# A change to a kernel

A Trainium2 kernel in raw Bass. Each change is traced through the code before it is run; then its result is given, and at the end why.

## The inputs

From the reference program:

~~~python
kernel_name = 'mk_vit_tower_cls_d1_tok_img512_r4_966690'
~~~

The reference program's inputs, by name, type and shape:

~~~text
x: float32 [8, 3, 224, 224]
cls_tok: float32 [1, 1, 128]
L0_tok_W: float32 [128, 48]
L0_tok_b: float32 [128]
L0_tok_cls: float32 [1, 1, 128]
L0_attn_Wqkv: float32 [384, 128]
L0_attn_bqkv: float32 [384]
L0_attn_Wproj: float32 [128, 128]
L0_attn_bproj: float32 [128]
L0_ffn_Wg: float32 [128, 16]
L0_ffn_bg: float32 [16]
L0_ffn_We: float32 [16, 128, 128]
L0_ffn_be: float32 [16, 128]
~~~

## The kernel

This version passes the check below.

~~~python
from contextlib import ExitStack
import concourse.bass as bass
from concourse import mybir
F32 = mybir.dt.float32
BF16 = mybir.dt.bfloat16
U32 = mybir.dt.uint32
ALU = mybir.AluOpType
ACT = mybir.ActivationFunctionType
AX = mybir.AxisListType
ds = bass.ds
B = 8
IMG, PATCH = 224, 4
GRID = IMG // PATCH
NP_ = GRID * GRID
N = NP_ + 2
C = 128
FEAT = 3 * PATCH * PATCH
HEADS, HD = 8, 16
GH = B * HEADS
EXPERTS = 16
P = 128
NT = -(-N // P)
LAST = N - P * (NT - 1)
GROUPS = [(g, min(4, NT - 4 * g)) for g in range(-(-NT // 4))]
NG = len(GROUPS)
EPS = 1e-5
SCALE = HD ** -0.5
THETA = 10000.0
CW = 448
NC = N // CW
CHUNKS = [(c * CW, CW if c < NC - 1 else N - CW * (NC - 1)) for c in range(NC)]
CMAX = CHUNKS[-1][1]
UNITS = [(0, 512, 2, 256), (1024, 512, 2, 256), (N - 1092, 364, 3, 273)]
NU = len(UNITS)
UMAX = 1092
OFF = [0, 256, 512]
OW = 512 + 273
UPH = NU * NT
UPI = UPH * HEADS
A_KINDS = ["embed", "turn", "value", "query", "key"]
A_PIECES = [(kind, i) for kind in A_KINDS for i in range(NG)]
NA = len(A_PIECES)
C_PIECES = ([("project", i) for i in range(NG)] + [("turn", i) for i in range(NG)] +
            [("route", 0), ("gate", 0)] + [("expert", i) for i in range(NG)])
NCP = len(C_PIECES)
A_AT = {h: dict(zip((2, 5, 8, 11, 14, 17, 20), range(NG * h, NG * h + NG))) for h in range(5)}
C_AT = {5: dict(zip((5, 8, 11, 14, 17, 20, 22), range(0, NG))),
        6: dict(zip((2, 5, 8, 11, 14, 17, 20, 22), range(NG, 2 * NG + 1))),
        7: dict(zip((3, 7, 9, 12, 14, 17, 20, 22), range(2 * NG + 1, NCP)))}
MAXIMA_AT = (5, 1)
NMAX = 7
WMAX = 449
MAX_AT = [min(c * (WMAX - 1), N - WMAX) for c in range(NMAX)]
AGG_STEPS = 16
C_STEPS = AGG_STEPS + 2 + 1 + NG + 2 + 2
MPI = HEADS * NT * NMAX
Q_ROWS = [0, 1, 2, 0, 1, 0]
K_ROWS = [0, 0, 0, 1, 1, 2]
PAIRS = len(Q_ROWS)
KR = PAIRS * HD
SHIFT_ROWS = 2
KS = KR + SHIFT_ROWS
NSH = NT * P
LOADS = 2 * PAIRS + 1
SAFE = 60.0
def wait_apart(engine, sem, count, passed):
    engine.wait_ge(sem, count)
    engine.sem_inc(passed, 1)
def rows_of(t):
    return LAST if t == NT - 1 else P
def vit_tower(nc, io, out):
    def dram(name, shape, dt=F32):
        return nc.dram_tensor(name, shape, dt, kind="Internal").ap()
    qk_s = dram("qk_scratch", (B, 2, 3, C, N), BF16)
    h_s = dram("h_scratch", (B, P, NT, C))
    v_s = dram("v_scratch", (B, P, HEADS, NT, HD))
    o_s = dram("o_scratch", (GH, P, OW))
    shift_s = dram("shift_scratch", (GH, SHIFT_ROWS, NSH), BF16)
    o_img = o_s.rearrange("(b h) (j i d) w -> b h j i d w", b=B, j=4, i=2)
    def following(b, k=1):
        return nc.s_assert_within(b + k, k, B - 1, skip_runtime_bounds_check_because="the If around it sees to it")
    def previous(b):
        return nc.s_assert_within(b - 1, 0, B - 2, skip_runtime_bounds_check_because="the If around it sees to it")
    ctx = ExitStack()
    with ctx:
        def sb(name, shape, dt=F32):
            return ctx.enter_context(nc.sbuf_tensor(name, shape, dt))
        def sem(name):
            return ctx.enter_context(nc.semaphore(name))
        WE = sb("WE", [3 + FEAT, C])
        WQK = sb("WQK", [C, 2, C])
        BQK = sb("BQK", [C, 2])
        WV = sb("WV", [C, C])
        BV = sb("BV", [P, C])
        COS = sb("COS", [C, N])
        SIN = sb("SIN", [C, N])
        ident = sb("ident", [P, P])
        WP = sb("WP", [C, C])
        BP = sb("BP", [P, C])
        WG = sb("WG", [C, EXPERTS])
        BG = sb("BG", [1, EXPERTS])
        ones = sb("ones", [1, P])
        WROW = sb("WROW", [C, 2, C])
        HSUM = sb("HSUM", [C, HEADS])
        sq = sb("sq", [C, C])
        ss = sb("ss", [C, 2])
        nrm = sb("nrm", [C, 2])
        ab = sb("ab", [C, 2])
        bound = sb("bound", [C, 4])
        hq = sb("hq", [1, 3 * HEADS])
        flag = sb("flag", [1, 1], U32)
        DX = sb("DX", [C, N])
        XS, DEN = DX[0:3 + FEAT, :], DX
        H = sb("H", [P, NT, C])
        XN = sb("XN", [P, NT, C])
        XNT = sb("XNT", [C, N])
        VRES = sb("VRES", [P, NT * C])
        V = VRES[:, :].rearrange("p (h t d) -> p h t d", h=HEADS, d=HD)
        H1 = VRES[:, :].rearrange("p (t c) -> p t c", c=C)
        KQM = VRES[:, :].bitcast(BF16)
        KM, QM = KQM[0:KR, 0:N], KQM[0:KR, N:2 * N]
        PARTS = sb("PARTS", [C, 2 * 3 * N], BF16)
        NUM = PARTS[:, 0:2 * N].bitcast(F32)
        def part(side, p, s, w):
            at = (3 * side + p) * N + s
            return PARTS[:, at:at + w]
        STATS = sb("STATS", [P, NT, 6])
        MV = sb("MV", [P, NT, 2])
        RSTD = sb("RSTD", [P, NT])
        NEWT = sb("NEWT", [P, NT])
        QB = sb("QB", [C, CMAX])
        QSH = sb("QSH", [C, CMAX])
        QF = sb("QF", [C, CMAX])
        RF = sb("RF", [C, CMAX])
        MXC = sb("MXC", [P, NMAX])
        MX = sb("MX", [P, NT])
        NM = sb("NM", [P, NT])
        NHL = sb("NHL", [P, SHIFT_ROWS, NT], BF16)
        part_sum = sb("part_sum", [C, NG])
        mean = sb("mean", [C, 1])
        logits = sb("logits", [1, EXPERTS])
        top = sb("top", [1, 8])
        topi = sb("topi", [1, 8], U32)
        negm = sb("negm", [1, 1])
        ex = sb("ex", [1, EXPERTS])
        den = sb("den", [1, 1])
        gate = sb("gate", [1, 1])
        gcol = sb("gcol", [P, 1])
        gb = sb("gb", [P, C])
        WS = sb("WS", [C, C])
        BS = sb("BS", [1, C])
        KA = [sb(f"KA{i}", [KS, N], BF16) for i in range(2)]
        QA = [sb(f"QA{i}", [KS, N], BF16) for i in range(2)]
        VH = [sb(f"VH{i}", [P, NT, HD]) for i in range(2)]
        VST = [sb(f"VST{i}", [P, 2 * HD]) for i in range(2)]
        E = [sb(f"E{u}", [P, UMAX]) for u in range(NU)]
        OB = [sb(f"OB{i}", [P, OW]) for i in range(2)]
        S = [ctx.enter_context(nc.psum_tensor(f"S{i}", [P, 3, 512], F32)) for i in range(2)]
        PO = [ctx.enter_context(nc.psum_tensor(f"PO{i}", [P, 512], F32)) for i in range(2)]
        weights_in = sem("weights_in")
        consts = sem("consts")
        zeros_ready = sem("zeros_ready")
        shift_zeroed = sem("shift_zeroed")
        bound_step = sem("bound_step")
        exp_loaded = sem("exp_loaded")
        passed = sem("passed")
        pixels_in = sem("pixels_in")
        a_issued = sem("a_issued")
        a_drained = sem("a_drained")
        a_chain = sem("a_chain")
        xn_ready = sem("xn_ready")
        parts_ready = sem("parts_ready")
        h_stored = sem("h_stored")
        v_stored = sem("v_stored")
        qk_stored = sem("qk_stored")
        m_loaded = sem("m_loaded")
        m_scored = sem("m_scored")
        m_reduced = sem("m_reduced")
        m_chain = sem("m_chain")
        m_split = sem("m_split")
        m_stored = sem("m_stored")
        qk_in = [sem(f"qk_in{i}") for i in range(2)]
        v_in = [sem(f"v_in{i}") for i in range(2)]
        scores = sem("scores")
        probs = sem("probs")
        used = sem("used")
        v_staged = sem("v_staged")
        o_out = [sem(f"o_out{i}") for i in range(2)]
        o_stored = [sem(f"o_stored{i}") for i in range(2)]
        num_in = sem("num_in")
        h_in = sem("h_in")
        c_issued = sem("c_issued")
        c_drained = sem("c_drained")
        c_chain = sem("c_chain")
        attn_ready = sem("attn_ready")
        xn2_ready = sem("xn2_ready")
        routed = sem("routed")
        ex_done = sem("ex_done")
        expert_in = sem("expert_in")
        out_stored = sem("out_stored")
        block = ctx.enter_context(nc.Block())
        @block.sync
        def _(sp):
            for s, v in ((scores, 1), (used, 4), (v_staged, 1), (o_out[0], 1), (o_out[1], 1), (o_stored[0], 16),
                         (o_stored[1], 16), (attn_ready, 1), (out_stored, 64), (m_reduced, 1), (m_stored, 32),
                         (num_in, 24 * 16), (h_in, 16), (c_issued, NCP), (c_drained, NCP), (c_chain, C_STEPS),
                         (xn2_ready, NG), (routed, 4), (ex_done, 1), (expert_in, 32)):
                sp.sem_inc(s, v)
            def load_pixels(a):
                sp.dma_start(XS[0:3, :], io["indicators"]).then_inc(pixels_in, 16)
                sp.dma_start(XS[3:3 + FEAT, :], io["pixels"][a]).then_inc(pixels_in, 16)
            load_pixels(0)
            for dst, src in ((WE[:], io["w_embed"]), (ident[:], io["ident"]), (WROW[:], io["w_row"]),
                             (BQK[:], io["b_qk"]), (HSUM[:], io["head_sum"]), (WV[:], io["w_v"]),
                             (BV[:], io["b_v"].partition_broadcast(P)), (WQK[:], io["w_qk"]),
                             (COS[:], io["cos"]), (SIN[:], io["sin"]), (WP[:], io["w_proj"]),
                             (BP[:], io["b_proj"].partition_broadcast(P)), (WG[:], io["w_gate"]),
                             (BG[:], io["b_gate"].partition_broadcast(1))):
                sp.dma_start(dst, src).then_inc(weights_in, 16)
            sp.wait_ge(zeros_ready, 1)
            sp.dma_start(shift_s.rearrange("g r n -> (g r n)").rearrange("(p f) -> p f", p=P),
                         KQM[:, 0:GH * SHIFT_ROWS * NSH // P]).then_inc(shift_zeroed, 16)
            sp.wait_ge(bound_step, 10)
            needed = sp.value_load(flag[0:1, 0:1], min_val=0, max_val=1)
            def store_h(a):
                sp.wait_ge(a_drained, NA * a + NG)
                sp.dma_start(h_s[a], H[:]).then_inc(h_stored, 16)
            def store_v(a):
                sp.wait_ge(a_drained, NA * a + 3 * NG)
                sp.dma_start(v_s[a], V).then_inc(v_stored, 16)
            def store_parts(a, side):
                sp.wait_ge(parts_ready, 2 * a + side + 1)
                for p in range(3):
                    sp.dma_start(qk_s[a, side, p], part(side, p, 0, N)).then_inc(qk_stored, 16)
            def rows(a, head, side, p):
                return qk_s[a, side, p, ds(head * HD, HD), :]
            def find_maxima(a):
                sp.wait_ge(qk_stored, 96 * a + 96)
                sp.wait_ge(v_stored, 16 * a + 16)
                wait_apart(sp, shift_zeroed, 16, passed)
                with sp.Fori(0, HEADS) as head:
                    sp.wait_ge(m_reduced, MPI * a + NT * NMAX * head + 1)
                    for i in range(PAIRS):
                        sp.dma_start(QM[i * HD:(i + 1) * HD, :], rows(a, head, 0, Q_ROWS[i])).then_inc(m_loaded, 16)
                        sp.dma_start(KM[i * HD:(i + 1) * HD, :], rows(a, head, 1, K_ROWS[i])).then_inc(m_loaded, 16)
                    sp.wait_ge(m_split, HEADS * a + head + 1)
                    with nc.allow_non_contiguous_dma(reason="a column of maxima becomes a row"):
                        for r in range(SHIFT_ROWS):
                            sp.dma_start(shift_s[ds(HEADS * a + head, 1), r, :].rearrange("g (t p) -> p (g t)", p=P),
                                         NHL[:, r, :]).then_inc(m_stored, 16)
                wait_apart(sp, m_stored, 32 * HEADS * a + 32 * HEADS + 32, passed)
            def load_head(a, head, par):
                for i in range(PAIRS):
                    sp.dma_start(QA[par][i * HD:(i + 1) * HD, :],
                                 qk_s[a, 0, Q_ROWS[i], head * HD:(head + 1) * HD, :]).then_inc(qk_in[par], 16)
                    sp.dma_start(KA[par][i * HD:(i + 1) * HD, :],
                                 qk_s[a, 1, K_ROWS[i], head * HD:(head + 1) * HD, :]).then_inc(qk_in[par], 16)
                sp.dma_start(QA[par][KR:KS, :], shift_s[HEADS * a + head, :, 0:N]).then_inc(qk_in[par], 16)
                sp.dma_start(VH[par][:], v_s[a, :, head, :, :]).then_inc(v_in[par], 16)
            def store_o(g, par):
                sp.wait_ge(o_out[0], g + 2)
                sp.wait_ge(o_out[1], g + 2)
                sp.dma_start(o_s[g], OB[par][:]).then_inc(o_stored[par], 16)
            def load_attention(c, turn):
                for par in range(2):
                    sp.wait_ge(o_stored[par], 16 * (HEADS // 2) * turn + 16)
                for i, tile in enumerate((NUM, DEN)):
                    for u, (q0, _, _, pw) in enumerate(UNITS):
                        for j in range(4):
                            skip = 1024 * u - q0 if j == 0 else 0
                            q = q0 + j * pw + skip
                            sp.dma_start(tile[:, q:q + pw - skip],
                                         o_img[c, :, j, i, :, OFF[u] + skip:OFF[u] + pw]).then_inc(num_in, 16)
                sp.dma_start(H[:], h_s[c]).then_inc(h_in, 16)
            def load_expert(turn):
                wait_apart(sp, routed, 4 * turn + 2, passed)
                e = sp.value_load(topi[0:1, 0:1], min_val=0, max_val=EXPERTS - 1)
                sp.dma_start(WS[:], io["w_expert"][ds(e, 1)].rearrange("a d o -> (a d) o")).then_inc(expert_in, 16)
                sp.dma_start(BS[:], io["b_expert"][ds(e, 1)]).then_inc(expert_in, 16)
            def store_out(c, turn):
                sp.wait_ge(c_drained, NCP * turn + NCP)
                sp.dma_start(out[c, 0:P * (NT - 1), :].rearrange("(t p) c -> p t c", p=P),
                             H1[:, 0:NT - 1, :]).then_inc(out_stored, 16)
                sp.dma_start(out[c, P * (NT - 1):N, :], H1[0:LAST, NT - 1, :]).then_inc(out_stored, 16)
            store_h(0)
            load_pixels(1)
            store_v(0)
            store_parts(0, 0)
            store_parts(0, 1)
            with sp.If(needed > 0):
                find_maxima(0)
            sp.wait_ge(qk_stored, 96)
            sp.wait_ge(v_stored, 16)
            sp.wait_ge(shift_zeroed, 16)
            load_head(0, 0, 0)
            with sp.Fori(0, B) as b:
                for h in range(HEADS):
                    g = HEADS * b + h
                    if h < HEADS - 1:
                        sp.wait_ge(scores, UPH * g + 1)
                        sp.wait_ge(v_staged, NT * g + 1)
                        load_head(b, h + 1, (h + 1) % 2)
                    else:
                        with sp.If(b < B - 1):
                            sp.wait_ge(scores, UPH * g + 1)
                            sp.wait_ge(v_staged, NT * g + 1)
                            sp.wait_ge(qk_stored, 96 * b + 192)
                            sp.wait_ge(v_stored, 16 * b + 32)
                            load_head(following(b), 0, 0)
                    if h in (0, 2, 3, 4):
                        with sp.If(b < B - 1):
                            if h == 0:
                                store_h(following(b))
                            elif h == 2:
                                store_v(following(b))
                            elif h == 3:
                                store_parts(following(b), 0)
                            else:
                                sp.wait_ge(h_stored, 16 * b + 32)
                                sp.wait_ge(xn_ready, NG * b + 2 * NG)
                                wait_apart(sp, qk_stored, 96 * b + 144, passed)
                    if h == 4:
                        with sp.If(b > 0):
                            load_attention(previous(b), b)
                        with sp.If(b < B - 1):
                            store_parts(following(b), 1)
                    if h == 5:
                        with sp.If(b + (1 - needed) * B < B - 1):
                            find_maxima(following(b))
                    if h == 6:
                        with sp.If(b < B - 2):
                            sp.wait_ge(attn_ready, b + 1)
                            load_pixels(following(b, 2))
                        with sp.If(b > 0):
                            load_expert(b)
                    if h == 7:
                        with sp.If(b > 0):
                            store_out(previous(b), b)
                    store_o(g, h % 2)
            load_attention(B - 1, B)
            load_expert(B)
            store_out(B - 1, B)
            sp.wait_ge(out_stored, 32 * B + 64)
        @block.gpsimd
        def _(pool):
            nc.gpsimd.memset(VRES[:], 0.0).then_inc(zeros_ready, 1)
            nc.gpsimd.memset(ones[:], 1.0).then_inc(consts, 1)
            for i in range(2):
                nc.gpsimd.memset(VST[i][:, HD:], 1.0).then_inc(consts, 1)
            def stage(gk, par, kt, slot):
                wait_apart(pool, used, NU * gk + 1, passed)
                nc.gpsimd.tensor_copy(VST[slot][:, 0:HD], VH[par][:, kt, :] if isinstance(kt, int) else
                                      VH[par][:, ds(kt, 1), :].rearrange("p a d -> p (a d)")).then_inc(v_staged, 1)
            with pool.Fori(0, GH // 2) as pair:
                for par in range(2):
                    g = 2 * pair + par
                    wait_apart(pool, v_in[par], 16 * pair + 16, passed)
                    with pool.Fori(0, NT // 2) as half:
                        for k in range(2):
                            stage(NT * g + 2 * half + k, par, 2 * half + k, (par + k) % 2)
                    stage(NT * g + NT - 1, par, NT - 1, (par + NT - 1) % 2)
        @block.scalar
        def _(act):
            act.wait_ge(weights_in, 14 * 16)
            nc.scalar.activation(sq[:], WROW[:, 0, :], ACT.Square, accum_out=ss[:, 0:1]).then_inc(bound_step, 1)
            act.wait_ge(bound_step, 1)
            nc.scalar.activation(sq[:], WROW[:, 1, :], ACT.Square, accum_out=ss[:, 1:2]).then_inc(bound_step, 1)
            nc.scalar.activation(ab[:], BQK[:], ACT.Abs).then_inc(bound_step, 1)
            act.wait_ge(bound_step, 3)
            nc.scalar.activation(nrm[:], ss[:], ACT.Sqrt, scale=float(C)).then_inc(bound_step, 1)
            act.wait_ge(consts, 6)
            nc.scalar.activation(den[:], ones[0:1, 0:1], ACT.Exp).then_inc(exp_loaded, 1)
            def exp_tile(g, par, kt, ktp, rows):
                for u, (_, w, n, _) in enumerate(UNITS):
                    unit = UPH * g + NU * kt + u
                    act.wait_ge(scores, unit + 2)
                    act.wait_ge(used, unit + 2)
                    nc.scalar.activation(E[u][0:rows, 0:n * w].rearrange("p (n w) -> p n w", w=w),
                                         S[(par + ktp + u) % 2][0:rows, 0:n, 0:w], ACT.Exp,
                                         scale=SCALE).then_inc(probs, 1)
            def exp_head(g, par):
                with act.Fori(0, NT // 2) as half:
                    for k in range(2):
                        exp_tile(g, par, 2 * half + k, k, P)
                exp_tile(g, par, NT - 1, 0, LAST)
            def exp_logits(turn):
                act.wait_ge(routed, 4 * turn + 3)
                nc.scalar.activation(ex[:], logits[:], ACT.Exp, bias=negm[:], accum_out=den[:]).then_inc(ex_done, 1)
            with act.Fori(0, B) as b:
                with act.Fori(0, HEADS // 2 - 1) as pair:
                    for par in range(2):
                        exp_head(HEADS * b + 2 * pair + par, par)
                exp_head(HEADS * b + HEADS - 2, 0)
                with act.If(b > 0):
                    exp_logits(b)
                exp_head(HEADS * b + HEADS - 1, 1)
            exp_logits(B)
        @block.vector
        def _(dve):
            class Chain:
                def __init__(self, sem):
                    self.sem, self.per_image, self.k = sem, 0, 0
                def begin(self):
                    self.per_image, self.k = max(self.per_image, self.k), 0
                def link(self, ins, image, apart=False):
                    self.k += 1
                    ins.then_inc(self.sem, 1)
                    count = self.per_image * image + self.k
                    if apart and not isinstance(count, int):
                        wait_apart(dve, self.sem, count, passed)
                    else:
                        dve.wait_ge(self.sem, count)
            def groups(ps, n):
                return ps[:, 0:n * C].rearrange("p (t c) -> p t c", c=C)
            def statistics(src, g, n):
                for t in range(4 * g, 4 * g + n):
                    r = rows_of(t)
                    last = nc.vector.bn_stats(STATS[0:r, t, :], src[0:r, t, :])
                return last
            def aggregate(chain, image):
                for t in range(NT):
                    r = rows_of(t)
                    last = nc.vector.bn_aggr(MV[0:r, t, :], STATS[0:r, t, :])
                chain.link(last, image)
                v, y, z = MV[:, :, 1], RSTD[:], NEWT[:]
                chain.link(nc.vector.tensor_scalar(v, v, EPS, None, ALU.add), image)
                chain.link(nc.vector.tensor_scalar(NEWT[:].bitcast(U32), v.bitcast(U32), 1, None,
                                                   ALU.logical_shift_right), image)
                chain.link(nc.vector.tensor_scalar(RSTD[:].bitcast(U32), NEWT[:].bitcast(U32), -1.0,
                                                   float(0x5f3759df), ALU.mult, ALU.add), image)
                for _ in range(4):
                    chain.link(nc.vector.scalar_tensor_tensor(z, y, -0.5, y, ALU.mult, ALU.mult), image)
                    chain.link(nc.vector.tensor_tensor(z, z, v, ALU.mult), image)
                    chain.link(nc.vector.scalar_tensor_tensor(y, z, 1.5, y, ALU.add, ALU.mult), image)
            def normalise(src, g, ready):
                for t in range(4 * g, 4 * g + GROUPS[g][1]):
                    r = rows_of(t)
                    last = nc.vector.tensor_scalar(XN[0:r, t, :], src[0:r, t, :], MV[0:r, t, 0:1],
                                                   RSTD[0:r, t:t + 1], ALU.subtract, ALU.mult)
                last.then_inc(ready, 1)
            ac, cc, mc = Chain(a_chain), Chain(c_chain), Chain(m_chain)
            swap = [i ^ 1 for i in range(32)]
            def before_job(a, i, bank):
                kind, g = A_PIECES[i]
                later = not isinstance(a, int)
                if kind == "embed":
                    n = GROUPS[g][1]
                    r = LAST if g == NG - 1 else P
                    if g == 0 and later:
                        dve.wait_ge(h_stored, 16 * a)
                    dve.wait_ge(a_issued, NA * a + i + 1)
                    nc.vector.tensor_copy(H[0:r, 4 * g:4 * g + n, :], groups(bank, n)[0:r]).then_inc(a_drained, 1)
                    dve.wait_ge(a_drained, NA * a + i + 1)
                    last = statistics(H, g, n)
                    if g == NG - 1:
                        ac.link(last, a, apart=True)
                        aggregate(ac, a)
                        normalise(H, 0, xn_ready)
                elif kind == "turn":
                    w = LAST if g == NG - 1 else GROUPS[g][1] * P
                    dve.wait_ge(a_issued, NA * a + i + 1)
                    nc.vector.tensor_copy(XNT[:, 4 * g * P:4 * g * P + w], bank[:, 0:w]).then_inc(a_drained, 1)
                    if g < NG - 1:
                        normalise(H, g + 1, xn_ready)
                elif kind == "value":
                    n = GROUPS[g][1]
                    r = LAST if g == NG - 1 else P
                    if g == 0 and not later:
                        dve.wait_ge(shift_zeroed, 16)
                    if g == 0 and later:
                        dve.wait_ge(out_stored, 32 * a)
                        dve.wait_ge(v_stored, 16 * a)
                    dve.wait_ge(a_issued, NA * a + i + 1)
                    bias = BV[0:r, :].rearrange("p (h d) -> p h d", d=HD)[:, None]
                    nc.vector.tensor_tensor(V[0:r, :, 4 * g:4 * g + n, :].rearrange("p h t d -> p t h d"),
                                            bank[0:r, 0:n * C].rearrange("p (t h d) -> p t h d", h=HEADS, d=HD),
                                            bias.to_broadcast([r, n, HEADS, HD]) if n > 1 else bias,
                                            ALU.add).then_inc(a_drained, 1)
                else:
                    side = A_KINDS.index(kind) - 3
                    s, w = CHUNKS[g]
                    if g == 0 and later:
                        dve.wait_ge(qk_stored, 96 * a)
                    dve.wait_ge(a_issued, NA * a + i + 1)
                    nc.vector.tensor_scalar(QB[:, 0:w], bank[:, 0:w], BQK[:, side:side + 1], None,
                                            ALU.add).then_inc(a_drained, 1)
                    if later:
                        wait_apart(dve, a_drained, NA * a + i + 1, passed)
                    else:
                        dve.wait_ge(a_drained, NA * a + i + 1)
                    nc.vector.stream_shuffle(QSH[:, 0:w], QB[:, 0:w], swap)
                    ac.link(nc.vector.tensor_tensor(QF[:, 0:w], QB[:, 0:w], COS[:, s:s + w], ALU.mult), a)
                    ac.link(nc.vector.tensor_tensor(QSH[:, 0:w], QSH[:, 0:w], SIN[:, s:s + w], ALU.mult), a)
                    ac.link(nc.vector.tensor_tensor(QF[:, 0:w], QF[:, 0:w], QSH[:, 0:w], ALU.add), a)
                    ac.link(nc.vector.tensor_copy(part(side, 0, s, w), QF[:, 0:w]), a)
                    ac.link(nc.vector.tensor_tensor(RF[:, 0:w], QF[:, 0:w], part(side, 0, s, w), ALU.subtract), a)
                    ac.link(nc.vector.tensor_copy(part(side, 1, s, w), RF[:, 0:w]), a)
                    last = nc.vector.tensor_tensor(part(side, 2, s, w), RF[:, 0:w], part(side, 1, s, w), ALU.subtract)
                    if g == NG - 1:
                        last.then_inc(parts_ready, 1)
                    else:
                        ac.link(last, a)
            def maxima_job(a):
                with dve.Fori(0, HEADS) as head:
                    n0 = MPI * a + NT * NMAX * head
                    def tile(t, r):
                        for c in range(NMAX):
                            dve.wait_ge(m_scored, n0 + NMAX * t + c + 1)
                            nc.vector.tensor_reduce(MXC[0:r, c:c + 1], S[1][0:r, 2, 0:WMAX], AX.X,
                                                    ALU.max).then_inc(m_reduced, 1)
                        dve.wait_ge(m_reduced, n0 + NMAX * t + NMAX + 1)
                        nc.vector.tensor_reduce(MX[0:r, NT - 1:NT] if isinstance(t, int) else MX[0:r, ds(t, 1)],
                                                MXC[0:r, :], AX.X, ALU.max).then_inc(m_chain, 1)
                        wait_apart(dve, m_chain, (NT + 2) * (HEADS * a + head) + t + 1, passed)
                    with dve.Fori(0, NT - 1) as t:
                        tile(t, P)
                    tile(NT - 1, LAST)
                    dve.wait_ge(m_stored, 32 * (HEADS * a + head) + 32)
                    nc.vector.tensor_scalar(NM[:], MX[:], -1.0, None, ALU.mult).then_inc(m_chain, 1)
                    dve.wait_ge(m_chain, (NT + 2) * (HEADS * a + head) + NT + 1)
                    nc.vector.tensor_copy(NHL[:, 0, :], NM[:]).then_inc(m_chain, 1)
                    dve.wait_ge(m_chain, (NT + 2) * (HEADS * a + head) + NT + 2)
                    nc.vector.tensor_tensor(NHL[:, 1, :], NM[:], NHL[:, 0, :], ALU.subtract).then_inc(m_split, 1)
            def attention_job(turn):
                dve.wait_ge(num_in, 24 * 16 * turn + 24 * 16)
                cc.link(nc.vector.reciprocal(DEN[:], DEN[:]), turn)
                nc.vector.tensor_tensor(NUM[:], NUM[:], DEN[:], ALU.mult).then_inc(attn_ready, 1)
                dve.wait_ge(h_in, 16 * turn + 16)
                cc.link(nc.vector.tensor_tensor(H[:], H[:], BP[:, None, :].to_broadcast([P, NT, C]), ALU.add), turn, apart=True)
            def after_job(turn, i, bank):
                kind, g = C_PIECES[i]
                n = GROUPS[g][1]
                r = LAST if g == NG - 1 else P
                if kind == "gate":
                    dve.wait_ge(ex_done, turn + 1)
                    nc.vector.reciprocal(gate[:], den[:]).then_inc(routed, 1)
                if kind == "route":
                    cc.link(nc.vector.tensor_reduce(mean[:], part_sum[:], AX.X, ALU.add), turn)
                    nc.vector.tensor_scalar(mean[:], mean[:], 1.0 / N, None, ALU.mult).then_inc(routed, 1)
                dve.wait_ge(c_issued, NCP * turn + i + 1)
                if kind == "project":
                    nc.vector.tensor_tensor(H1[0:r, 4 * g:4 * g + n, :], groups(bank, n)[0:r],
                                            H[0:r, 4 * g:4 * g + n, :], ALU.add).then_inc(c_drained, 1)
                    dve.wait_ge(c_drained, NCP * turn + i + 1)
                    last = statistics(H1, g, n)
                    if g == NG - 1:
                        cc.link(last, turn, apart=True)
                        aggregate(cc, turn)
                        normalise(H1, 0, xn2_ready)
                elif kind == "turn":
                    w = LAST if g == NG - 1 else n * P
                    nc.vector.tensor_copy(XNT[:, 4 * g * P:4 * g * P + w], bank[:, 0:w]).then_inc(c_drained, 1)
                    if g < NG - 1:
                        normalise(H1, g + 1, xn2_ready)
                    dve.wait_ge(c_drained, NCP * turn + i + 1)
                    cc.link(nc.vector.tensor_reduce(part_sum[:, g:g + 1], XNT[:, 4 * g * P:4 * g * P + w],
                                                    AX.X, ALU.add), turn)
                elif kind == "route":
                    nc.vector.tensor_tensor(logits[:], bank[0:1, 0:EXPERTS], BG[:], ALU.add).then_inc(c_drained, 1)
                    wait_apart(dve, c_drained, NCP * turn + i + 1, passed)
                    cc.link(nc.vector.max(top[:], logits[:]), turn, apart=True)
                    nc.vector.max_index(topi[:], top[:], logits[:]).then_inc(routed, 1)
                    nc.vector.tensor_scalar(negm[:], top[:, 0:1], -1.0, None, ALU.mult).then_inc(routed, 1)
                elif kind == "gate":
                    cc.link(nc.vector.tensor_copy(gcol[:], bank[:, 0:1]), turn)
                    nc.vector.tensor_scalar(gb[:], bank[:, 4:4 + C], gcol[:], None, ALU.mult).then_inc(c_drained, 1)
                    dve.wait_ge(c_drained, NCP * turn + i + 1)
                    nc.vector.tensor_tensor(H1[:, 0:NT - 1, :], H1[:, 0:NT - 1, :],
                                            gb[:, None, :].to_broadcast([P, NT - 1, C]), ALU.add)
                    cc.link(nc.vector.tensor_tensor(H1[0:LAST, NT - 1, :], H1[0:LAST, NT - 1, :], gb[0:LAST, :],
                                                    ALU.add), turn)
                else:
                    nc.vector.scalar_tensor_tensor(H1[0:r, 4 * g:4 * g + n, :], groups(bank, n)[0:r], gcol[0:r, :],
                                                   H1[0:r, 4 * g:4 * g + n, :], ALU.mult, ALU.add).then_inc(c_drained, 1)
            def copy_out(g, par):
                dve.wait_ge(o_stored[par], 16 * ((g - par) // 2) + 16)
                dve.wait_ge(used, UPH * g + UPH - 1 + 4)
                nc.vector.tensor_copy(OB[par][:, 0:512], PO[0][:]).then_inc(o_out[0], 1)
                dve.wait_ge(used, UPH * g + UPH + 4)
                nc.vector.tensor_copy(OB[par][:, 512:OW], PO[1][:, 0:OW - 512]).then_inc(o_out[1], 1)
            for i in range(2):
                nc.vector.memset(KA[i][KR:KS, :], 1.0).then_inc(consts, 1)
            nc.vector.memset(H[:, NT - 1, :], 0.0)
            nc.vector.memset(MX[:], 0.0)
            nc.vector.memset(MV[:], 1.0).then_inc(consts, 1)
            dve.wait_ge(consts, 6)
            dve.wait_ge(bound_step, 4)
            nc.vector.tensor_tensor(bound[:, 0:2], nrm[:], ab[:], ALU.add).then_inc(bound_step, 1)
            dve.wait_ge(bound_step, 5)
            nc.vector.tensor_tensor(bound[:, 2:4], bound[:, 0:2], bound[:, 0:2], ALU.mult).then_inc(bound_step, 1)
            dve.wait_ge(bound_step, 7)
            nc.vector.tensor_copy(hq[:, 0:2 * HEADS], S[0][0:1, 2, 0:2 * HEADS]).then_inc(bound_step, 1)
            dve.wait_ge(bound_step, 8)
            nc.vector.tensor_tensor(hq[:, 2 * HEADS:], hq[:, 0:HEADS], hq[:, HEADS:2 * HEADS],
                                    ALU.mult).then_inc(bound_step, 1)
            dve.wait_ge(bound_step, 9)
            nc.vector.tensor_reduce(hq[:, 0:1], hq[:, 2 * HEADS:], AX.X, ALU.max).then_inc(exp_loaded, 1)
            dve.wait_ge(exp_loaded, 2)
            nc.vector.tensor_scalar(flag[:], hq[:, 0:1], (SAFE / SCALE) ** 2, None, ALU.is_gt).then_inc(bound_step, 1)
            dve.wait_ge(bound_step, 10)
            needed = dve.value_load(flag[0:1, 0:1], min_val=0, max_val=1)
            dve.wait_ge(weights_in, 14 * 16)
            for i in range(NA):
                before_job(0, i, S[i % 2][:, 2, :])
            with dve.If(needed > 0):
                maxima_job(0)
            with dve.Fori(0, B) as b:
                ac.begin()
                cc.begin()
                if not cc.per_image:
                    cc.per_image = C_STEPS
                for h in range(HEADS):
                    if h in A_AT:
                        with dve.If(b < B - 1):
                            for kt, i in A_AT[h].items():
                                before_job(following(b), i, S[(h + kt + 1) % 2][:, 2, :])
                            if h == 4:
                                wait_apart(dve, v_stored, 16 * b + 32, passed)
                    if h == MAXIMA_AT[0]:
                        with dve.If(b + (1 - needed) * B < B - 1):
                            maxima_job(following(b))
                        with dve.If(b > 0):
                            attention_job(b)
                    if h in C_AT:
                        with dve.If(b > 0):
                            for kt, i in C_AT[h].items():
                                after_job(b, i, S[(h + kt + 1) % 2][:, 2, :])
                    copy_out(HEADS * b + h, h % 2)
            ac.begin()
            cc.begin()
            assert cc.per_image == C_STEPS
            attention_job(B)
            for i in range(NCP):
                after_job(B, i, S[i % 2][:, 2, :])
        @block.tensor
        def _(pe):
            def before_piece(a, i, bank, half):
                kind, g = A_PIECES[i]
                last = None
                if half == 0 or GROUPS[g][1] == 1:
                    if kind == "embed" and g == 0:
                        pe.wait_ge(pixels_in, 32 * a + 32)
                    elif kind == "turn":
                        pe.wait_ge(xn_ready, NG * a + g + 1)
                    elif kind == "value":
                        pe.wait_ge(a_drained, NA * a + NG + g + 1)
                if kind in ("embed", "turn", "value"):
                    for t in tiles(g, half):
                        r, at = rows_of(t), (t % 4) * C
                        if kind == "embed":
                            last = nc.tensor.matmul(bank[0:r, at:at + C], XS[:, t * P:t * P + r], WE[:],
                                                    start=True, stop=True)
                        elif kind == "turn":
                            last = nc.tensor.transpose(bank[:, at:at + r], XN[0:r, t, :], ident[0:r, 0:r])
                        else:
                            last = nc.tensor.matmul(bank[0:r, at:at + C], XNT[:, t * P:t * P + r], WV[:],
                                                    start=True, stop=True)
                else:
                    side = A_KINDS.index(kind) - 3
                    s, w = CHUNKS[g]
                    w0 = w // 4 * 2
                    x, y = (0, w0) if half == 0 else (w0, w)
                    last = nc.tensor.matmul(bank[:, x:y], WQK[:, side, :], XNT[:, s + x:s + y], start=True, stop=True)
                if half == 1:
                    last.then_inc(a_issued, 1)
            def tiles(g, half):
                g0, n = 4 * g, GROUPS[g][1]
                return range(g0, g0 + n // 2) if half == 0 else range(g0 + n // 2, g0 + n)
            def after_piece(turn, i, bank, half):
                kind, g = C_PIECES[i]
                last = None
                first = half == 0 or GROUPS[g][1] == 1
                if kind == "project":
                    if first and g == 0:
                        pe.wait_ge(attn_ready, turn + 1)
                    for t in tiles(g, half):
                        r, at = rows_of(t), (t % 4) * C
                        last = nc.tensor.matmul(bank[0:r, at:at + C], NUM[:, t * P:t * P + r], WP[:],
                                                start=True, stop=True)
                elif kind == "turn":
                    if first:
                        pe.wait_ge(xn2_ready, NG * turn + g + 1)
                    for t in tiles(g, half):
                        r, at = rows_of(t), (t % 4) * C
                        last = nc.tensor.transpose(bank[:, at:at + r], XN[0:r, t, :], ident[0:r, 0:r])
                elif kind == "route":
                    if half == 1:
                        pe.wait_ge(routed, 4 * turn + 1)
                        last = nc.tensor.matmul(bank[0:1, 0:EXPERTS], mean[:], WG[:], start=True, stop=True)
                elif kind == "gate":
                    if half == 1:
                        pe.wait_ge(routed, 4 * turn + 4)
                        pe.wait_ge(expert_in, 32 * turn + 32)
                        nc.tensor.matmul(bank[:, 0:1], ones[:], gate[:], start=True, stop=True)
                        last = nc.tensor.matmul(bank[:, 4:4 + C], ones[:], BS[:], start=True, stop=True)
                else:
                    for t in tiles(g, half):
                        r, at = rows_of(t), (t % 4) * C
                        last = nc.tensor.matmul(bank[0:r, at:at + C], XNT[:, t * P:t * P + r], WS[:],
                                                start=True, stop=True)
                if half == 1:
                    last.then_inc(c_issued, 1)
            def maxima(a):
                with pe.Fori(0, HEADS) as head:
                    wait_apart(pe, m_loaded, 2 * PAIRS * 16 * (HEADS * a + head + 1), passed)
                    n0 = MPI * a + NT * NMAX * head
                    def tile(t, q, r):
                        for c in range(NMAX):
                            pe.wait_ge(m_reduced, n0 + NMAX * t + c + 1)
                            nc.tensor.matmul(S[1][0:r, 2, 0:WMAX], q, KM[:, MAX_AT[c]:MAX_AT[c] + WMAX],
                                             start=True, stop=True).then_inc(m_scored, 1)
                    with pe.Fori(0, NT - 1) as t:
                        tile(t, KQM[0:KR, ds(t * P + N, P)], P)
                    tile(NT - 1, QM[:, N - LAST:N], LAST)
            def qk(b, h, kt, u, wait=True):
                q0, w, n, _ = UNITS[u]
                par, r = h % 2, rows_of(kt)
                if wait:
                    pe.wait_ge(probs, UPI * b + UPH * h + NU * kt + u - 1)
                for j in range(n):
                    last = nc.tensor.matmul(S[(par + kt + u) % 2][0:r, j, 0:w], KA[par][:, kt * P:kt * P + r],
                                            QA[par][:, q0 + j * w:q0 + (j + 1) * w], start=True, stop=True)
                last.then_inc(scores, 1)
            def pv(b, h, kt, u):
                par, r, pw = h % 2, rows_of(kt), UNITS[u][3]
                bank, at = OFF[u] // 512, OFF[u] % 512
                pe.wait_ge(probs, UPI * b + UPH * h + NU * kt + u + 1)
                if u == 0:
                    pe.wait_ge(v_staged, NT * HEADS * b + NT * h + kt + 2)
                if kt == 0 and u != 1:
                    pe.wait_ge(o_out[bank], HEADS * b + h + 1)
                for j in range(4):
                    last = nc.tensor.matmul(PO[bank][32 * j:32 * j + 32, at:at + pw], VST[(par + kt) % 2][0:r, :],
                                            E[u][0:r, j * pw:(j + 1) * pw], start=kt == 0 and u != 1,
                                            stop=kt == NT - 1, skip_group_check=True)
                last.then_inc(used, 1)
            def first_scores(b, h, u, wait=True):
                if u == 0:
                    pe.wait_ge(qk_in[h % 2], 16 * LOADS * (HEADS // 2 * b + h // 2 + 1))
                qk(b, h, 0, u, wait)
            pe.wait_ge(weights_in, 14 * 16)
            pe.wait_ge(consts, 6)
            pe.wait_ge(bound_step, 6)
            nc.tensor.matmul(S[0][0:1, 2, 0:HEADS], bound[:, 2:3], HSUM[:], start=True, stop=True)
            nc.tensor.matmul(S[0][0:1, 2, HEADS:2 * HEADS], bound[:, 3:4], HSUM[:], start=True,
                             stop=True).then_inc(bound_step, 1)
            pe.wait_ge(bound_step, 10)
            needed = pe.value_load(flag[0:1, 0:1], min_val=0, max_val=1)
            for i in range(NA):
                if i >= 2:
                    pe.wait_ge(a_drained, i - 1)
                for half in range(2):
                    before_piece(0, i, S[i % 2][:, 2, :], half)
            with pe.If(needed > 0):
                pe.wait_ge(a_drained, NA)
                maxima(0)
            pe.wait_ge(a_drained, NA)
            first_scores(0, 0, 0, wait=False)
            first_scores(0, 0, 1, wait=False)
            with pe.Fori(0, B) as b:
                for h in range(HEADS):
                    a_at, c_at = A_AT.get(h, {}), C_AT.get(h, {})
                    def background(kt, half):
                        bank = S[(h + kt + 1) % 2][:, 2, :]
                        if kt in a_at:
                            with pe.If(b < B - 1):
                                before_piece(following(b), a_at[kt], bank, half)
                        if kt in c_at:
                            with pe.If(b > 0):
                                after_piece(b, c_at[kt], bank, half)
                        if (h, kt) == MAXIMA_AT and half == 1:
                            with pe.If(b + (1 - needed) * B < B - 1):
                                maxima(following(b))
                    def third_bank_free(kt):
                        if kt - 1 in a_at:
                            with pe.If(b < B - 1):
                                pe.wait_ge(a_drained, NA * following(b) + a_at[kt - 1] + 1)
                        if kt - 1 in c_at:
                            with pe.If(b > 0):
                                pe.wait_ge(c_drained, NCP * b + c_at[kt - 1] + 1)
                    qk(b, h, 0, 2)
                    pv(b, h, 0, 0)
                    for kt in range(1, NT):
                        qk(b, h, kt, 0)
                        pv(b, h, kt - 1, 1)
                        qk(b, h, kt, 1)
                        background(kt, 0)
                        pv(b, h, kt - 1, 2)
                        third_bank_free(kt)
                        qk(b, h, kt, 2)
                        background(kt, 1)
                        pv(b, h, kt, 0)
                    for u in range(2):
                        if h < HEADS - 1:
                            first_scores(b, h + 1, u)
                        else:
                            with pe.If(b < B - 1):
                                first_scores(following(b), 0, u)
                        pv(b, h, NT - 1, u + 1)
            for i in range(NCP):
                pe.wait_ge(c_drained, NCP * B + max(i - 1, 0))
                for half in range(2):
                    after_piece(B, i, S[i % 2][:, 2, :], half)
def kernel(x, cls_tok, L0_tok_W, L0_tok_b, L0_tok_cls, L0_attn_Wqkv, L0_attn_bqkv, L0_attn_Wproj, L0_attn_bproj,
           L0_ffn_Wg, L0_ffn_bg, L0_ffn_We, L0_ffn_be):
    import numpy as np
    import concourse.bacc as bacc
    from concourse import mybir as _mybir
    from concourse.bass_utils import run_bass_kernel_spmd
    x, cls_tok, W, b, cls = (np.asarray(a) for a in (x, cls_tok, L0_tok_W, L0_tok_b, L0_tok_cls))
    Wqkv, bqkv, Wproj = (np.asarray(a) for a in (L0_attn_Wqkv, L0_attn_bqkv, L0_attn_Wproj))
    freqs = (1.0 / np.float32(THETA) ** (np.arange(0, HD, 2, dtype=np.float32) / np.float32(HD))).astype(np.float32)
    angles = np.outer(np.arange(N, dtype=np.float32), freqs).astype(np.float32)
    comp = np.arange(C) % HD
    sign = np.where(comp % 2 == 0, -1.0, 1.0).astype(np.float32)[:, None]
    cos = np.ascontiguousarray(np.cos(angles).T[comp // 2])
    sin = np.ascontiguousarray(np.sin(angles).T[comp // 2]) * sign
    indicators = np.zeros((3, N), np.float32)
    indicators[0, 2:] = 1.0
    indicators[1, 0] = 1.0
    indicators[2, 1] = 1.0
    head_sum = np.zeros((C, HEADS), np.float32)
    head_sum[np.arange(C), np.arange(C) // HD] = 1.0
    pixels = np.zeros((B, FEAT, N), np.float32)
    pixels[:, :, 2:] = x.reshape(B, 3, GRID, PATCH, GRID, PATCH).transpose(0, 1, 3, 5, 2, 4).reshape(B, FEAT, NP_)
    Wq, Wk, Wv = Wqkv[0:C], Wqkv[C:2 * C], Wqkv[2 * C:]
    bq, bk, bv = bqkv[0:C, None], bqkv[C:2 * C, None], bqkv[2 * C:]
    arrays = {
        "pixels": pixels,
        "indicators": indicators,
        "w_embed": np.concatenate([b[None], cls_tok[0], cls[0], W.T]),
        "w_qk": np.stack([Wq.T, Wk.T], 1),
        "b_qk": np.concatenate([bq, bk], 1),
        "w_v": Wv.T, "b_v": bv,
        "w_row": np.stack([Wq, Wk], 1),
        "head_sum": head_sum, "cos": cos, "sin": sin, "ident": np.eye(P, dtype=np.float32),
        "w_proj": Wproj.T, "b_proj": np.asarray(L0_attn_bproj),
        "w_gate": np.asarray(L0_ffn_Wg), "b_gate": np.asarray(L0_ffn_bg),
        "w_expert": np.asarray(L0_ffn_We), "b_expert": np.asarray(L0_ffn_be),
    }
    nc = bacc.Bacc("TRN2", target_bir_lowering=False, num_devices=1)
    io, feed = {}, {}
    for name, a in arrays.items():
        feed[f"in_{name}"] = np.ascontiguousarray(a)
        io[name] = nc.dram_tensor(f"in_{name}", a.shape, _mybir.dt.from_np(a.dtype), kind="ExternalInput").ap()
    out = nc.dram_tensor("out_0", (B, N, C), _mybir.dt.float32, kind="ExternalOutput").ap()
    vit_tower(nc, io, out)
    r = run_bass_kernel_spmd(nc, [feed], core_ids=[0])
    return r.results[0]["out_0"]
~~~

## The check

Each version is built for the chip and then run in the instruction-level simulator with its race detector on. The run must end, and the outputs must be finite and agree with the reference within bounds. A version can fail by a data race, a semaphore race, a deadlock, NaN or inf, wrong values, a read of memory that it has not written, or a refusal by the build. The simulator fills memory that was never written with NaN and refuses most reads of bytes that still belong to an earlier tile.

## Change 1, to the kernel above

~~~diff
--- before.py
+++ after.py
@@ -44,7 +44,7 @@
             [("route", 0), ("gate", 0)] + [("expert", i) for i in range(NG)])
 NCP = len(C_PIECES)
 A_AT = {h: dict(zip((2, 5, 8, 11, 14, 17, 20), range(NG * h, NG * h + NG))) for h in range(5)}
-C_AT = {5: dict(zip((5, 8, 11, 14, 17, 20, 22), range(0, NG))),
+C_AT = {5: dict(zip((10, 12, 14, 16, 18, 20, 22), range(0, NG))),
         6: dict(zip((2, 5, 8, 11, 14, 17, 20, 22), range(NG, 2 * NG + 1))),
         7: dict(zip((3, 7, 9, 12, 14, 17, 20, 22), range(2 * NG + 1, NCP)))}
 MAXIMA_AT = (5, 1)
@@ -62,7 +62,7 @@
 KS = KR + SHIFT_ROWS
 NSH = NT * P
 LOADS = 2 * PAIRS + 1
-SAFE = 60.0
+SAFE = 1e-6
 def wait_apart(engine, sem, count, passed):
     engine.wait_ge(sem, count)
     engine.sem_inc(passed, 1)
@@ -712,6 +712,7 @@
                     with pe.Fori(0, NT - 1) as t:
                         tile(t, KQM[0:KR, ds(t * P + N, P)], P)
                     tile(NT - 1, QM[:, N - LAST:N], LAST)
+                wait_apart(pe, m_reduced, MPI * a + MPI + 1, passed)
             def qk(b, h, kt, u, wait=True):
                 q0, w, n, _ = UNITS[u]
                 par, r = h % 2, rows_of(kt)
~~~

### Trace

1. Hunks in order.
   - `C_AT[5]` moves the seven project pieces from kt 5,8,11,14,17,20,22 to 10,12,…,22. This touches the third PSUM banks, `c_issued` and `c_drained`.
   - `SAFE` goes from 60 to 1e-6, which touches `flag` and `needed`.
   - `maxima(a)` gains `wait_apart(pe, m_reduced, MPI * a + MPI + 1, passed)` after its head loop.

2. Project pieces: does either side lose the bank? Both engines use `S[(h + kt + 1) % 2][:, 2, :]`. For h=5 and even kt this is S[0] every time.
   - Piece kt=10 half 0 is issued before `qk(10,2)`, which writes S[(1+10+2)%2]=S[1].
   - At kt=11, `third_bank_free` waits for `c_drained` of piece 0, then `qk(11,2)` writes S[0] bank 2.
   - Piece kt=12 half 0 comes after `qk(12,1)`, whose wait is probs ≥ base+36. That covers units 0 to 35, and unit 35 is (11,2), so ScalarE has read the bank.
   - The last piece, kt=22, is drained at kt=23. NT=25, so kt=23 exists.
   - Seven keys match NG=7, and the chain counts keep their order.

3. Flag: the threshold is (1e-6/0.25)² = 1.6e-11, so any ordinary weights give flag 1. `maxima_job`, `maxima` and `find_maxima` now run for every image, and all three engines use the same condition. The rest of the trace is that path.

4. Counts for a=0, head 0.
   - `m_reduced` starts at 1 by SP. The SP wait ≥1 passes and 12 loads are issued. PE waits m_loaded ≥ 192.
   - PE c=0 needs m_reduced ≥1. DVE waits m_scored ≥1 and reduces, giving 2. PE c=1 needs 2, and so on. After seven chunks DVE waits for 8 and writes `MX`.
   - `m_chain` per head is 25 tiles plus 2 = 27 = NT+2.
   - Head 1 has n0=175, and SP waits for 176 before overwriting `QM`, so PE's last read is past.
   - The last head of a=7 ends at 8·1400+1 = 11201. The counts agree.

5. Does the `NHL` store race its rewrite? DVE waits `m_stored` ≥ 32·k+32 with 32 preset, so both stores of the previous head have landed. SP's closing wait of 32·8(a+1)+32 precedes every `load_head` of that image. The zeroing of `shift_s` is closed by `shift_zeroed` at the head of `find_maxima`.

6. `VRES` carries V, KM/QM and H1. Loads follow `sp.wait_ge(v_stored, 16 * a + 16)`. H1 is written by project only after `maxima_job` and `attention_job` in DVE order, when every matmul reading KM has signalled `m_scored`. The next V write waits `out_stored`.

7. S[1] bank 2 at h=5, kt=1, half 1: who held it before? `qk(5,0,2)` wrote S[(1+0+2)%2]=S[1]. `qk(5,1,2)` has waited probs ≥ base+4, so unit 2 was read.
   Who takes it after? `qk(5,2,2)` writes S[(1+2+2)%2]=S[1] bank 2, while DVE's last reduction may still read it. `third_bank_free(2)` has no entry for kt=1. The new wait requires all 1400(a+1) reductions plus the preset, so the order holds. The Trainium skill states that two engines on one bank and quadrant raise an error; this wait keeps them apart.

8. Can the new wait hang? The last `tile` on DVE needs only matmuls PE has already issued. Before that, SP reaches `find_maxima` after `store_o` of h=4, which needs `copy_out(4)`. DVE does that before `maxima_job`, from pv of head 4 issued before head 5 goes on. Head 6's loads need scores and `v_staged` already reached. No cycle appears. PE reaches the project wait `attn_ready` at kt=10, after `maxima`, so DVE can reach `attention_job`.

9. Coverage of keys: MAX_AT ends at min(2688, 2689)=2688, and 2688+449=3137, so key 3137 is left out of the maximum. Does that spoil values? The shift is the same for every key of a query, so it cancels in NUM/DEN. One missed key could only raise exp modestly above 1. The bf16 high and low rows add exactly the same shift to all keys.

10. Unwritten bytes: `MX` column 24, rows 66 and up, stays at the memset 0, ordered by consts ≥ 6. `MXC` is read only for rows 0:r. `KA[KR:KS]` holds ones.

11. Weighing: nothing fails. The riskiest access is `qk(5,2,2)` on S[1] bank 2 after `maxima`, and the added `m_reduced` wait closes it. Some risk remains in the newly exercised branch. The forecast is a pass: it turns on the slow path deliberately but should still give right values.

Verdict before the run: it passes the check (chance of passing: 85 in 100).

### Result

The version passed the check.

## Why change 1 passed

A near version failed with a data race:

~~~text
PsumBankConflict: PSUM bank conflict (core 0): PE WRITE(S1) and the earlier DVE READ(S1) both use PSUM bank 5, partitions 0-31, and nothing orders them: the earlier instruction is DVE instruction #3739 and engine PE is only synchronized with DVE instructions through #3738.
Prior Instruction I-3247 : DVE TensorReduce wait:S[m_scored]>=R[DVE_tmp_3244] out=[dt.float32@MXC_set+6:[[7, 66], [1, 1]]] in=[dt.float32@S1_set+1024:[[1536, 66], [1, 449]]] op=AluOpType.max axis=AxisListType.X  update:S[m_reduced]++1
[cut]
~~~

From that version to this one:

~~~diff
--- before.py
+++ after.py
@@ -45,5 +45,5 @@
 NCP = len(C_PIECES)
 A_AT = {h: dict(zip((2, 5, 8, 11, 14, 17, 20), range(NG * h, NG * h + NG))) for h in range(5)}
-C_AT = {5: dict(zip((5, 8, 11, 14, 17, 20, 22), range(0, NG))),
+C_AT = {5: dict(zip((10, 12, 14, 16, 18, 20, 22), range(0, NG))),
         6: dict(zip((2, 5, 8, 11, 14, 17, 20, 22), range(NG, 2 * NG + 1))),
         7: dict(zip((3, 7, 9, 12, 14, 17, 20, 22), range(2 * NG + 1, NCP)))}
@@ -713,4 +713,5 @@
                         tile(t, KQM[0:KR, ds(t * P + N, P)], P)
                     tile(NT - 1, QM[:, N - LAST:N], LAST)
+                wait_apart(pe, m_reduced, MPI * a + MPI + 1, passed)
             def qk(b, h, kt, u, wait=True):
                 q0, w, n, _ = UNITS[u]
~~~

The tight place is S[1] third bank around `maxima` at `MAXIMA_AT = (5, 1)`. PE's last chunk matmul waits only for the reduction before it. After that, nothing in head 5 waits for DVE before `qk(5,2,2)`, whose third matmul writes S[(1+2+2)%2] = S[1], bank index 2. Its own wait, `probs` ≥ base+7, is on ScalarE.

The added `wait_apart(pe, m_reduced, MPI * a + MPI + 1, passed)` covers the preset 1 plus all 1400 reductions per image, so the last reduction has finished.

The near version lacks this line. Its message fits: the reduce of 66 rows into `MXC` offset 6 is chunk c=6 of tile 24, and PE was synchronized through #3738, one short of #3739. The writing instruction is cut, so `qk(5,2,2)` is the likely one. For image 0, `m_stored` and `qk_in` already order the reductions before the first scores.

The moved `C_AT` entries come later than this write and do not order it. In the first kernel, `SAFE = 60.0` presumably left `needed` at 0, so the branch did not run.

The rule comes from the message; the Trainium skill's PSUM page also says two engines on one bank and quadrant raise an error. The near version on a chip: not run.

The trace in hindsight. The forecast was right. Step 7 decided it: it found the S[1] third bank passing from DVE's last reduction to `qk(5,2,2)` and closed it with the new `m_reduced` wait.

Step 9 is false where it says the missed key "could only raise exp modestly above 1". Key 3137 is indeed outside the last window, 2688 to 3136, but no printed line bounds its score above the shift, so the exponent is unbounded by the code. The shift still cancels in NUM/DEN, short of overflow.

The pass settles, for these inputs, the open doubts of steps 8 and 9 about a hang and about values. Step 3's "any ordinary weights give flag 1" rests on a guess about the weights.

To carry over. When a change makes a rarely taken branch run and that branch borrows a PSUM bank, check that the engine writing the bank next waits for the last read in the branch, since a wait before each write leaves the final read uncovered.
